# Start-up hand-over from the head chunks to the quad pipeline: earlier quad 1 transposes, an earlier third load, and narrower first-trip waits on vector, tensor and sync queues

A Trainium2 kernel in raw Bass, reviewed for correctness before it was run.

## The reference

~~~python
import numpy as np
import jax
import jax.numpy as jnp
def _softmax(x, axis=-1):
    return jax.nn.softmax(x, axis=axis)
def _gelu(x):
    return jax.nn.gelu(x, approximate=True)
def _silu(x):
    return jax.nn.silu(x)
def _sigmoid(x):
    return jax.nn.sigmoid(x)
def _layernorm(x, axis=-1, eps=1e-05):
    m = jnp.mean(x, axis=axis, keepdims=True)
    v = jnp.var(x, axis=axis, keepdims=True)
    return (x - m) / jnp.sqrt(v + eps)
def _scatter_add(tgt, idx, src, axis=0):
    return tgt.at[idx].add(src)
def _segment_sum(src, seg, n):
    return jax.ops.segment_sum(src, seg, n)
kernel_name = 'mk_cond_resid_d1_seqx_r2_babfcd'
def setup_inputs(seed: int=0):
    np.random.seed(seed)
    _w = jnp.asarray
    def _rec_inputs():
        import jax
        import jax.numpy as jnp
        _rk = jax.random.key(seed)
        x = 4.136e-05 + 0.9999 * jax.random.normal(jax.random.fold_in(_rk, 1), (128, 128, 512), jnp.float32)
        _lenS = 128 - jax.random.randint(jax.random.fold_in(_rk, 7), (128,), 0, max(1, 128 // 4) + 1, jnp.int32)
        _lenS2 = 128 - jax.random.randint(jax.random.fold_in(_rk, 8), (128,), 0, max(1, 128 // 4) + 1, jnp.int32)
        cond_1024 = -0.00499425 + 1.0058 * jax.random.normal(jax.random.fold_in(_rk, 11), (128, 512), jnp.float32)
        return (x, cond_1024)
    x, cond_1024 = _rec_inputs()
    def _L0_cond_setup():
        import jax, jax.numpy as jnp
        import numpy as np
        B, N, D, C = (32, 128, 512, 512)
        key = jax.random.key(seed)
        k1, k2, k3, k4 = jax.random.split(key, 4)
        scale = 1.0 / np.sqrt(D)
        return {'encoded_utterance': jax.random.normal(k1, (B, D), dtype=jnp.float32), 'element_embeddings': jax.random.normal(k2, (B, N, D), dtype=jnp.float32), 'weight_matrix': jax.random.normal(k3, (2 * D, C), dtype=jnp.float32) * scale, 'W_proj': jax.random.normal(k4, (D, D), dtype=jnp.float32) * scale, 'b_proj': jnp.zeros((D,), dtype=jnp.float32)}
    _L0_cond_all = _L0_cond_setup()
    _L0_cond_in = {k: v for k, v in _L0_cond_all.items() if k in ('weight_matrix', 'W_proj', 'b_proj')}
    del _L0_cond_all
    return {'x': x, 'cond_1024': cond_1024, 'L0_cond_weight_matrix': _L0_cond_in['weight_matrix'], 'L0_cond_W_proj': _L0_cond_in['W_proj'], 'L0_cond_b_proj': _L0_cond_in['b_proj']}
def reference(x, cond_1024, L0_cond_weight_matrix, L0_cond_W_proj, L0_cond_b_proj):
    import jax
    import jax.numpy as jnp
    def _L0_cond_ref(encoded_utterance, element_embeddings, weight_matrix, W_proj, b_proj):
        import jax, jax.numpy as jnp
        import numpy as np
        B, N, D, C = (32, 128, 512, 512)
        u = jax.nn.gelu(encoded_utterance @ W_proj + b_proj, approximate=False)
        W_u, W_e = (weight_matrix[:D], weight_matrix[D:])
        logits = (u @ W_u)[:, None, :] + jnp.einsum('bnd,dc->bnc', element_embeddings, W_e)
        return logits
    x = x + _L0_cond_ref(cond_1024, x, L0_cond_weight_matrix, L0_cond_W_proj, L0_cond_b_proj)
    return x
_drawn_inputs = setup_inputs
def setup_inputs(seed=0):
    import zlib
    import numpy as np
    out = dict(_drawn_inputs(seed))
    spreads = {'L0_cond_b_proj': (0.0, 0.1)}
    factors = {}
    for name, (base, spread) in spreads.items():
        noise = np.random.default_rng([zlib.crc32(name.encode()), seed]).standard_normal(out[name].shape)
        drawn = base * np.exp(spread * noise) if base else spread * noise
        out[name] = jnp.asarray(drawn.astype(out[name].dtype))
    for name, factor in factors.items():
        out[name] = (out[name] * factor).astype(out[name].dtype)
    return out
~~~

## The kernel before

This version passed the check below.

~~~python
from contextlib import ExitStack
import concourse.bass as bass
from concourse import mybir
F32 = mybir.dt.float32
F32R = mybir.dt.float32r
BF16 = mybir.dt.bfloat16
ALU = mybir.AluOpType
ACT = mybir.ActivationFunctionType
P = 128
Q = 32
NQ = P // Q
TILES_PER_CHUNK = 2
HEAD_CHUNKS = 4
QUAD = 4
WARM_UP = 6
WARM_ON = 8
def build_cond_residual(nc, x, cond, weight_matrix, w_proj, b_proj, out):
    B, N, D = x.shape
    C = weight_matrix.shape[1]
    assert B == P and D == C == 4 * P
    NJ = D // P
    NM = B // Q
    T = TILES_PER_CHUNK
    H = C // 2
    TILE = NM * P
    S = QUAD * P
    HEAD = HEAD_CHUNKS * T
    QUADS = (N - HEAD) // QUAD
    assert T == 2 and HEAD == 2 * QUAD and HEAD + QUADS * QUAD == N and QUADS % 2 == 0
    w_u_dram = weight_matrix[0:D, :].rearrange("(p j) c -> p j c", j=NJ)
    w_e_dram = weight_matrix[D:2 * D, :].rearrange("(p j) c -> p j c", j=NJ)
    w_proj_dram = w_proj.rearrange("(p j) c -> p j c", j=NJ)
    b_proj_rows = b_proj.unsqueeze(0).to_broadcast([P, D])
    x_dram = x.rearrange("(i m) n (q w) -> q i m n w", m=NM, q=NQ)
    with ExitStack() as ctx:
        def sb(name, shape, dt=F32):
            return ctx.enter_context(nc.sbuf_tensor(name, shape, dt))
        def sem(name):
            return ctx.enter_context(nc.semaphore(name))
        head_raw = sb("head_raw", [P, HEAD * TILE])
        quad_raw = [sb(f"quad_raw{s}", [P, QUAD * TILE]) for s in range(2)]
        work = [sb(f"work{s}", [P, 6 * S]) for s in range(2)]
        hi = [sb(f"hi{s}", [P, 7 * S], F32R) for s in range(2)]
        lo = [sb(f"lo{s}", [P, 7 * S], F32R) for s in range(2)]
        y = [sb(f"y{s}", [P, QUAD, C]) for s in range(2)]
        snap_rows = [sb(f"snap_rows{s}", [P, T * H]) for s in range(4)]
        snap2 = [rows[:, :].rearrange("p (t c) -> p t c", t=T) for rows in snap_rows[0:2]]
        snap5 = [rows[:, :].rearrange("p (t c) -> p t c", t=T) for rows in snap_rows[2:4]]
        w_e = sb("w_e", [P, NJ, C])
        w_hi = sb("w_hi", [P, NJ, C], F32R)
        w_lo = sb("w_lo", [P, NJ, C], F32R)
        t_hi = sb("t_hi", [P, 4, T, H], F32R)
        t_lo = sb("t_lo", [P, 4, T, H], F32R)
        w_proj_sb = sb("w_proj_sb", [P, NJ, C])
        w_u = sb("w_u", [P, NJ, C])
        cond_sb = sb("cond_sb", [B, D])
        cond_t = sb("cond_t", [P, NJ, B])
        u_t = sb("u_t", [P, NJ, B])
        bias = sb("bias", [P, C])
        bias_step = sb("bias_step", [P, H])
        ident = sb("ident", [P, P])
        zeros = sb("zeros", [P, C], BF16)
        scratch = sb("scratch", [P, 1])
        banks = [ctx.enter_context(nc.psum_tensor(f"banks{s}", [P, T, C], F32)) for s in range(4)]
        def of_chunk(bufs, c):
            return bufs[c // 2][:, c % 2 * T * S:(c % 2 + 1) * T * S].rearrange("p (t j b) -> p t j b", t=T, j=NJ)
        x_t = [of_chunk(work, c) for c in range(HEAD_CHUNKS)]
        x_hi = [of_chunk(hi, c) for c in range(HEAD_CHUNKS)]
        x_lo = [of_chunk(lo, c) for c in range(HEAD_CHUNKS)]
        t_sum = [work[n // 2][:, (4 + n % 2) * S:(5 + n % 2) * S].rearrange("p (j c) -> p j c", j=T) for n in range(4)]
        b_proj_sb, h, u = snap_rows[0], snap_rows[2], snap_rows[3]
        direct = head_raw[:, 0:T * TILE].rearrange("p (t d) -> p t d", t=T)
        direct_psum = [banks[2][:, t, :].rearrange("p (j b) -> p j b", j=NJ) for t in range(T)]
        flip_psum = banks[3][:, 1, :].rearrange("p (j b) -> p j b", j=NJ)
        h_psum = banks[3][:, 0, :]
        bias_psum = banks[3][:, 0, :]
        UP, A22, S1, S2, S3, S4 = 0, 2, 3, 4, 5, 6
        W_A22, W_S3, W_S2, W_S4 = 2, 3, 4, 5
        def slot(buf, at, count=1):
            return buf[:, at * S:(at + count) * S].rearrange("p (r b) -> p r b", b=P)
        a_up = [slot(work[s], 0, 2) for s in range(2)]
        a11 = [slot(work[s], 0) for s in range(2)]
        a12 = [slot(work[s], 1) for s in range(2)]
        a22 = [slot(work[s], W_A22) for s in range(2)]
        s3 = [slot(work[s], W_S3) for s in range(2)]
        s2 = [slot(work[s], W_S2) for s in range(2)]
        s4 = [slot(work[s], W_S4) for s in range(2)]
        def bank(n):
            return banks[n // 2][:, n % 2, :]
        a21 = bank(0).rearrange("p (r b) -> p r b", b=P)
        s1 = bank(1).rearrange("p (r b) -> p r b", b=P)
        a_bank = [bank(2).rearrange("p (t c) -> p t c", t=T), bank(6).rearrange("p (t c) -> p t c", t=T)]
        c_bank = [bank(3).rearrange("p (t c) -> p t c", t=T), bank(5).rearrange("p (t c) -> p t c", t=T)]
        b_bank = bank(4).rearrange("p (t c) -> p t c", t=T)
        left, right = slice(0, H), slice(H, C)
        upper, lower = slice(0, T), slice(T, 2 * T)
        cond_loaded = sem("cond_loaded")
        w_proj_loaded = sem("w_proj_loaded")
        b_proj_loaded = sem("b_proj_loaded")
        w_e_loaded = [sem(f"w_e_loaded{j}") for j in range(NJ)]
        direct_loaded = [sem(f"direct_loaded{t}") for t in range(T)]
        direct_flipped = sem("direct_flipped")
        direct_hi_ready = sem("direct_hi_ready")
        w_u_loaded = sem("w_u_loaded")
        head_loaded = [sem(f"head_loaded{n}") for n in range(HEAD_CHUNKS)]
        quad_loaded = [sem(f"quad_loaded{s}") for s in range(2)]
        zeros_ready = sem("zeros_ready")
        scratch_written = sem("scratch_written")
        ident_zeroed = sem("ident_zeroed")
        ident_ready = sem("ident_ready")
        cond_flipped = sem("cond_flipped")
        cond_ready = sem("cond_ready")
        h_summed = sem("h_summed")
        h_ready = sem("h_ready")
        u_ready = sem("u_ready")
        u_flipped = sem("u_flipped")
        u_t_ready = sem("u_t_ready")
        bias_summed = sem("bias_summed")
        bias_copied = sem("bias_copied")
        bias_ready = sem("bias_ready")
        w_diag_ready = sem("w_diag_ready")
        w_hi_ready = [sem(f"w_hi_ready{j}") for j in range(NJ)]
        w_lo_ready = [sem(f"w_lo_ready{j}") for j in range(NJ)]
        t_summed = sem("t_summed")
        t_hi_ready = sem("t_hi_ready")
        t_lo_ready = sem("t_lo_ready")
        turned = sem("turned")
        head_hi_ready = sem("head_hi_ready")
        direct_lo_ready = sem("direct_lo_ready")
        head_lo_ready = sem("head_lo_ready")
        multiplied = sem("multiplied")
        evacuated = sem("evacuated")
        up_turned = sem("up_turned")
        a21_turned = sem("a21_turned")
        a22_turned = sem("a22_turned")
        s1_ready = sem("s1_ready")
        s2_ready = sem("s2_ready")
        s3_ready = sem("s3_ready")
        s4_ready = sem("s4_ready")
        up_hi = sem("up_hi")
        a22_hi = sem("a22_hi")
        s1_hi = sem("s1_hi")
        s2_hi = sem("s2_hi")
        s3_hi = sem("s3_hi")
        s4_hi = sem("s4_hi")
        up_lo = sem("up_lo")
        a22_lo = sem("a22_lo")
        s1_lo = sem("s1_lo")
        s2_lo = sem("s2_lo")
        s3_lo = sem("s3_lo")
        s4_lo = sem("s4_lo")
        m1_done = sem("m1_done")
        m2_done = sem("m2_done")
        m3_done = sem("m3_done")
        m4_done = sem("m4_done")
        m5_done = sem("m5_done")
        m6_done = sem("m6_done")
        m7_done = sem("m7_done")
        a_seeded = sem("a_seeded")
        b_seeded = sem("b_seeded")
        c_seeded = sem("c_seeded")
        snap2_taken = sem("snap2_taken")
        snap5_taken = sem("snap5_taken")
        c11_out = sem("c11_out")
        c12_out = sem("c12_out")
        c21_out = sem("c21_out")
        c22_out = sem("c22_out")
        stored = [sem(f"stored{s}") for s in range(2)]
        last_stored = sem("last_stored")
        block = ctx.enter_context(nc.Block())
        LOADS = NQ * 16
        def raw_rows(buf, count):
            return buf[:, 0:count * TILE].rearrange("p (m n w) -> p m n w", m=NM, n=count)
        def head_chunk(c):
            return head_raw[:, c * T * TILE:(c + 1) * T * TILE].rearrange("p (m n w) -> p m n w", m=NM, n=T)
        def stores_before(k, p):
            return (k - p) * 8 + 16
        @block.sync
        def _(sp):
            def load_head(c):
                for q in range(NQ):
                    sp.dma_start(head_chunk(c)[Q * q:Q * (q + 1)],
                                 x_dram[q, :, :, c * T:(c + 1) * T, :]).then_inc(head_loaded[c], 16)
            def load_quad(k, p):
                for q in range(NQ):
                    sp.dma_start(raw_rows(quad_raw[p], QUAD)[Q * q:Q * (q + 1)],
                                 x_dram[q, :, :, bass.ds(HEAD + k * QUAD, QUAD), :]).then_inc(quad_loaded[p], 16)
            for t in range(T):
                sp.dma_start(direct[:, t, :], x[:, t, :]).then_inc(direct_loaded[t], 16)
            for j in range(NJ):
                sp.dma_start(w_e[:, j, :], w_e_dram[:, j, :]).then_inc(w_e_loaded[j], 16)
            sp.dma_start(cond_sb[:, :], cond).then_inc(cond_loaded, 16)
            sp.dma_start(w_proj_sb[:, :, :], w_proj_dram).then_inc(w_proj_loaded, 16)
            sp.dma_start(b_proj_sb[:, :], b_proj_rows).then_inc(b_proj_loaded, 16)
            load_head(1)
            sp.dma_start(w_u[:, :, :], w_u_dram).then_inc(w_u_loaded, 16)
            load_head(2)
            load_head(3)
            load_quad(0, 0)
            load_quad(1, 1)
            sp.wait_ge(evacuated, 2)
            sp.dma_start(out[:, 0:QUAD, :], y[0][:, :, :]).then_inc(stored[0], 16)
            sp.wait_ge(evacuated, HEAD_CHUNKS)
            sp.dma_start(out[:, QUAD:2 * QUAD, :], y[1][:, :, :]).then_inc(stored[1], 16)
            def period(k, p, load, store):
                if load:
                    sp.wait_ge(a22_turned, k + 1)
                    load_quad(k + 2, p)
                if store:
                    sp.wait_ge(c12_out, k)
                    sp.wait_ge(c11_out, k)
                    sp.wait_ge(c21_out, k)
                    sp.dma_start(out[:, bass.ds(HEAD + (k - 1) * QUAD, QUAD), :],
                                 y[1 - p][:, :, :]).then_inc(stored[1 - p], 16)
            period(0, 0, True, False)
            period(1, 1, True, True)
            with sp.Fori(1, QUADS // 2 - 1) as it:
                for p in range(2):
                    period(it * 2 + p, p, True, True)
            period(QUADS - 2, 0, False, True)
            period(QUADS - 1, 1, False, True)
            n = N - QUAD
            sp.wait_ge(c11_out, QUADS)
            sp.wait_ge(c12_out, QUADS)
            sp.dma_start(out[:, n:n + T, :], y[1][:, upper, :]).then_inc(last_stored, 16)
            sp.wait_ge(c22_out, QUADS)
            sp.dma_start(out[:, n + T:n + QUAD, right], y[1][:, lower, right]).then_inc(last_stored, 16)
            sp.wait_ge(c21_out, QUADS)
            sp.dma_start(out[:, n + T:n + QUAD, left], y[1][:, lower, left]).then_inc(last_stored, 16)
            sp.wait_ge(stored[0], 16 * (QUADS // 2 + 1))
            sp.wait_ge(stored[1], 16 * (QUADS // 2))
            sp.wait_ge(last_stored, 16 * 3)
        @block.gpsimd
        def _(pool):
            pool.memset(ident[:, :], 0.0).then_inc(ident_zeroed, 1)
            pool.wait_ge(ident_zeroed, 1)
            pool.affine_select(out=ident[:, :], in_=ident[:, :], compare_op=ALU.not_equal, fill=1.0,
                               base=0, pattern=[[-1, P]], channel_multiplier=1).then_inc(ident_ready, 1)
            b_of = w_e[:, :, :].rearrange("p (e j) (h c) -> p e h j c", e=2, h=2)
            b11, b12, b21, b22 = b_of[:, 0, 0], b_of[:, 0, 1], b_of[:, 1, 0], b_of[:, 1, 1]
            pool.wait_ge(w_diag_ready, NJ)
            pool.tensor_tensor(t_sum[0], b12, b11, ALU.subtract).then_inc(t_summed, 1)
            pool.tensor_tensor(t_sum[2], b22, b12, ALU.subtract).then_inc(t_summed, 1)
            pool.wait_ge(t_summed, 1)
            pool.tensor_tensor(t_sum[1], b22, t_sum[0], ALU.subtract).then_inc(t_summed, 1)
            pool.wait_ge(t_summed, 3)
            pool.tensor_tensor(t_sum[3], b21, t_sum[1], ALU.subtract).then_inc(t_summed, 1)
            for n in range(4):
                pool.wait_ge(t_hi_ready, n + 1)
                pool.tensor_tensor(t_lo[:, n, :, :], t_sum[n], t_hi[:, n, :, :].bitcast(F32),
                                   ALU.subtract).then_inc(t_lo_ready, 1)
            for c in range(2, HEAD_CHUNKS):
                pool.wait_ge(head_hi_ready, c)
                pool.tensor_tensor(x_lo[c], x_t[c], x_hi[c].bitcast(F32), ALU.subtract).then_inc(head_lo_ready, 1)
            def prepare(k, p):
                pool.wait_ge(up_hi, k + 1)
                pool.tensor_tensor(slot(lo[p], UP, 2), a_up[p], slot(hi[p], UP, 2).bitcast(F32),
                                   ALU.subtract).then_inc(up_lo, 1)
                pool.wait_ge(s2_ready, k + 1)
                pool.tensor_tensor(s4[p], a12[p], s2[p], ALU.subtract).then_inc(s4_ready, 1)
                pool.wait_ge(s2_hi, k + 1)
                pool.tensor_tensor(slot(lo[p], S2), s2[p], slot(hi[p], S2).bitcast(F32),
                                   ALU.subtract).then_inc(s2_lo, 1)
                pool.wait_ge(s4_hi, k + 1)
                pool.tensor_tensor(slot(lo[p], S4), s4[p], slot(hi[p], S4).bitcast(F32),
                                   ALU.subtract).then_inc(s4_lo, 1)
                pool.wait_ge(s3_hi, k + 1)
                pool.tensor_tensor(slot(lo[p], S3), s3[p], slot(hi[p], S3).bitcast(F32),
                                   ALU.subtract).then_inc(s3_lo, 1)
                pool.wait_ge(a22_hi, k + 1)
                pool.tensor_tensor(slot(lo[p], A22), a22[p], slot(hi[p], A22).bitcast(F32),
                                   ALU.subtract).then_inc(a22_lo, 1)
            prepare(0, 0)
            prepare(1, 1)
            with pool.Fori(1, QUADS // 2) as it:
                for p in range(2):
                    prepare(it * 2 + p, p)
        @block.scalar
        def _(act):
            act.wait_ge(zeros_ready, 1)
            act.activation(scratch[:, :], zeros[:, 0:1], ACT.Gelu).then_inc(scratch_written, 1)
            def head_hi(c):
                act.wait_ge(turned, c)
                act.copy(x_hi[c], x_t[c]).then_inc(head_hi_ready, 1)
            for t in range(T):
                act.wait_ge(direct_flipped, t + 1)
                act.copy(x_hi[0][:, t, :, :], direct_psum[t]).then_inc(direct_hi_ready, 1)
            for j in range(1, NJ):
                act.wait_ge(w_diag_ready, j + 1)
                act.copy(w_hi[:, j, :], w_e[:, j, :]).then_inc(w_hi_ready[j], 1)
            head_hi(1)
            for n in range(4):
                act.wait_ge(t_summed, 4)
                act.copy(t_hi[:, n, :, :], t_sum[n]).then_inc(t_hi_ready, 1)
            act.wait_ge(h_ready, 1)
            act.activation(u[:, :], h[:, :], ACT.Gelu).then_inc(u_ready, 1)
            act.wait_ge(u_flipped, 1)
            act.copy(u_t[:, :, :], flip_psum).then_inc(u_t_ready, 1)
            head_hi(2)
            head_hi(3)
            def up(k, p, first):
                act.wait_ge(up_turned, k + 1)
                if first:
                    act.wait_ge(multiplied, 2 * p + 1)
                else:
                    act.wait_ge(m2_done, k - 1)
                act.copy(slot(hi[p], UP, 2), a_up[p]).then_inc(up_hi, 1)
            def part(k, p, first, ready, source, at, used, done):
                act.wait_ge(ready, k + 1)
                if first:
                    act.wait_ge(multiplied, 2 * p + 2)
                else:
                    act.wait_ge(used, k - 1)
                act.copy(slot(hi[p], at), source).then_inc(done, 1)
            def hi_s1(k, p, first):
                part(k, p, first, s1_ready, s1, S1, m5_done, s1_hi)
            def hi_s2(k, p, first):
                part(k, p, first, s2_ready, s2[p], S2, m6_done, s2_hi)
            def hi_a22(k, p, first):
                part(k, p, first, a22_turned, a22[p], A22, m4_done, a22_hi)
            def hi_s4(k, p, first):
                part(k, p, first, s4_ready, s4[p], S4, m3_done, s4_hi)
            def hi_s3(k, p, first):
                part(k, p, first, s3_ready, s3[p], S3, m7_done, s3_hi)
            def seed_a(k, p, first):
                if first:
                    act.wait_ge(evacuated, (2, 4)[p])
                    act.wait_ge(bias_copied, 1)
                else:
                    act.wait_ge(c21_out, k - 1)
                act.copy(a_bank[p], bias[:, left].unsqueeze(1).to_broadcast([P, T, H])).then_inc(a_seeded, 1)
            def seed_c(k, p, first):
                if first:
                    act.wait_ge(evacuated, (2, 3)[p])
                    act.wait_ge(bias_ready, 1)
                else:
                    act.wait_ge(c12_out, k - 1)
                act.copy(c_bank[p], bias_step[:, :].unsqueeze(1).to_broadcast([P, T, H])).then_inc(c_seeded, 1)
            def c21(k, p):
                act.wait_ge(m4_done, k + 1)
                act.copy(y[p][:, lower, left], a_bank[p]).then_inc(c21_out, 1)
            def period(k, p, first, ahead):
                act.wait_ge(m1_done, k + 1)
                if first and p == 0:
                    act.wait_ge(evacuated, 3)
                else:
                    act.wait_ge(c11_out, k)
                act.copy(b_bank, a_bank[p]).then_inc(b_seeded, 1)
                early = first and p == 0
                if ahead:
                    seed_c(k + 1, 1 - p, early)
                    up(k + 1, 1 - p, early)
                act.wait_ge(m5_done, k + 1)
                if not first:
                    act.wait_ge(c22_out, k - 1)
                act.copy(snap5[p][:, :, :], c_bank[p]).then_inc(snap5_taken, 1)
                if not (first and p == 0):
                    c21(k - 1, 1 - p)
                if ahead:
                    seed_a(k + 1, 1 - p, early)
                    hi_s1(k + 1, 1 - p, early)
                act.wait_ge(m6_done, k + 1)
                if not first:
                    act.wait_ge(c12_out, k - 1)
                act.copy(snap2[p][:, :, :], a_bank[p]).then_inc(snap2_taken, 1)
                if ahead:
                    hi_s2(k + 1, 1 - p, early)
                    hi_a22(k + 1, 1 - p, early)
                    hi_s4(k + 1, 1 - p, early)
                    hi_s3(k + 1, 1 - p, early)
                act.wait_ge(m2_done, k + 1)
                act.wait_ge(stored[p], stores_before(k, p))
                act.copy(y[p][:, upper, left], b_bank).then_inc(c11_out, 1)
            up(0, 0, True)
            hi_a22(0, 0, True)
            hi_s1(0, 0, True)
            hi_s2(0, 0, True)
            hi_s3(0, 0, True)
            hi_s4(0, 0, True)
            seed_a(0, 0, True)
            seed_c(0, 0, True)
            period(0, 0, True, True)
            period(1, 1, True, True)
            with act.Fori(1, QUADS // 2 - 1) as it:
                for p in range(2):
                    period(it * 2 + p, p, False, True)
            period(QUADS - 2, 0, False, True)
            period(QUADS - 1, 1, False, False)
            c21(QUADS - 1, 1)
        @block.vector
        def _(dve):
            def transpose(out_, in_):
                return dve.transpose(out_, in_)
            def turn_chunk(c):
                dve.wait_ge(head_loaded[c], LOADS)
                for t in range(T):
                    last = transpose(x_t[c][:, t, :, :].rearrange("p j (i m) -> p m j i", m=NM),
                                     head_chunk(c)[:, :, t, :].rearrange("p m (k j) -> p m j k", k=Q))
                last.then_inc(turned, 1)
            def evacuate(c):
                dve.wait_ge(multiplied, c + 1)
                dve.tensor_tensor(y[c // 2][:, c % 2 * T:(c % 2 + 1) * T, :], banks[c][:, :, :],
                                  bias[:, :].unsqueeze(1).to_broadcast([P, T, C]), ALU.add).then_inc(evacuated, 1)
            def turn_quad(k, p, first):
                dve.wait_ge(quad_loaded[p], (k - p) * (LOADS // 2) + LOADS)
                rows = raw_rows(quad_raw[p], QUAD)
                high = rows[:, :, upper, :].rearrange("p m n (k j) -> p m j (n k)", k=Q)
                low = rows[:, :, lower, :].rearrange("p m n (k j) -> p m j (n k)", k=Q)
                by_block = "p (j r) (i m) -> p m j (r i)"
                if first:
                    dve.wait_ge(multiplied, 2 * p + 1)
                    dve.wait_ge(head_lo_ready, 1)
                else:
                    dve.wait_ge(s4_ready, k - 1)
                transpose(a_up[p].rearrange(by_block, r=T, m=NM), high).then_inc(up_turned, 1)
                if first and p == 0:
                    dve.wait_ge(evacuated, 1)
                else:
                    dve.wait_ge(s3_ready, k)
                transpose(a21.rearrange(by_block, r=T, m=NM), low[:, :, 0:2, :]).then_inc(a21_turned, 1)
                if first:
                    dve.wait_ge(head_lo_ready, 2)
                else:
                    dve.wait_ge(a22_lo, k - 1)
                transpose(a22[p].rearrange(by_block, r=T, m=NM), low[:, :, 2:4, :]).then_inc(a22_turned, 1)
            def combine_quad(k, p, first):
                dve.wait_ge(a21_turned, k + 1)
                dve.wait_ge(a22_turned, k + 1)
                if not (first and p == 0):
                    dve.wait_ge(s1_lo, k)
                    dve.wait_ge(s2_ready, k)
                dve.tensor_tensor(s1, a21, a22[p], ALU.add).then_inc(s1_ready, 1)
                dve.wait_ge(up_turned, k + 1)
                if not first:
                    dve.wait_ge(s3_lo, k - 1)
                dve.tensor_tensor(s3[p], a11[p], a21, ALU.subtract).then_inc(s3_ready, 1)
                dve.wait_ge(s1_hi, k + 1)
                if first:
                    dve.wait_ge(t_lo_ready, 4)
                dve.tensor_tensor(s2[p], s1, a11[p], ALU.subtract).then_inc(s2_ready, 1)
                dve.tensor_tensor(slot(lo[p], S1), s1, slot(hi[p], S1).bitcast(F32),
                                  ALU.subtract).then_inc(s1_lo, 1)
            def c12(k, p):
                dve.wait_ge(m3_done, k + 1)
                dve.wait_ge(snap2_taken, k + 1)
                dve.wait_ge(stored[p], stores_before(k, p))
                dve.tensor_tensor(y[p][:, upper, right], c_bank[p], snap2[p][:, :, :], ALU.add).then_inc(c12_out, 1)
            def c22(k, p):
                dve.wait_ge(m7_done, k + 1)
                dve.wait_ge(snap5_taken, k + 1)
                dve.tensor_tensor(y[p][:, lower, right], a_bank[p], snap5[p][:, :, :], ALU.add).then_inc(c22_out, 1)
            dve.memset(zeros[:, :], 0.0).then_inc(zeros_ready, 1)
            def add_identity(j):
                dve.wait_ge(w_e_loaded[j], 16)
                diag = w_e[:, j, :].rearrange("p (a r) -> p a r", r=NJ)[:, :, j]
                dve.tensor_tensor(diag, diag, ident[:, :], ALU.add).then_inc(w_diag_ready, 1)
            def split_direct(t):
                dve.wait_ge(direct_hi_ready, t + 1)
                dve.tensor_tensor(x_lo[0][:, t, :, :], direct_psum[t], x_hi[0][:, t, :, :].bitcast(F32),
                                  ALU.subtract).then_inc(direct_lo_ready, 1)
            def split_w(j):
                dve.wait_ge(w_hi_ready[j], 1)
                dve.tensor_tensor(w_lo[:, j, :], w_e[:, j, :], w_hi[:, j, :].bitcast(F32),
                                  ALU.subtract).then_inc(w_lo_ready[j], 1)
            dve.wait_ge(ident_ready, 1)
            add_identity(0)
            dve.wait_ge(w_diag_ready, 1)
            dve.tensor_copy(w_hi[:, 0, :], w_e[:, 0, :]).then_inc(w_hi_ready[0], 1)
            split_direct(0)
            add_identity(1)
            split_direct(1)
            add_identity(2)
            add_identity(3)
            for j in range(NJ):
                split_w(j)
            dve.wait_ge(cond_flipped, 1)
            dve.tensor_copy(cond_t[:, :, :], flip_psum).then_inc(cond_ready, 1)
            turn_chunk(1)
            dve.wait_ge(head_hi_ready, 1)
            dve.tensor_tensor(x_lo[1], x_t[1], x_hi[1].bitcast(F32), ALU.subtract).then_inc(direct_lo_ready, 1)
            dve.wait_ge(h_summed, 1)
            dve.wait_ge(b_proj_loaded, 16)
            dve.tensor_tensor(h[:, :], h_psum, b_proj_sb[:, :], ALU.add).then_inc(h_ready, 1)
            turn_chunk(2)
            turn_chunk(3)
            dve.wait_ge(bias_summed, 1)
            dve.tensor_copy(bias[:, :], bias_psum).then_inc(bias_copied, 1)
            dve.wait_ge(bias_copied, 1)
            dve.tensor_tensor(bias_step[:, :], bias_psum[:, right], bias[:, left], ALU.subtract).then_inc(bias_ready, 1)
            evacuate(0)
            evacuate(1)
            turn_quad(0, 0, True)
            combine_quad(0, 0, True)
            evacuate(2)
            evacuate(3)
            def period(k, p, first, ahead):
                if not (first and p == 0):
                    c22(k - 1, 1 - p)
                if ahead:
                    early = first and p == 0
                    turn_quad(k + 1, 1 - p, early)
                    combine_quad(k + 1, 1 - p, early)
                c12(k, p)
            period(0, 0, True, True)
            period(1, 1, True, True)
            with dve.Fori(1, QUADS // 2 - 1) as it:
                for p in range(2):
                    period(it * 2 + p, p, False, True)
            period(QUADS - 2, 0, False, True)
            period(QUADS - 1, 1, False, False)
            c22(QUADS - 1, 1)
        @block.tensor
        def _(pe):
            def warm(count):
                for _ in range(count):
                    pe.matmul(banks[3][:, 0, :], zeros[:, 0:P], zeros[:, :], start=True, stop=True)
            def flip(psum, cols, done):
                for j in range(NJ):
                    last = pe.transpose(psum[:, j, :], cols[:, j, :], ident[:, :])
                last.then_inc(done, 1)
            def by_j(rows):
                return rows.rearrange("b (p j) -> b j p", j=NJ)
            pe.wait_ge(zeros_ready, 1)
            warm(WARM_UP)
            pe.wait_ge(ident_ready, 1)
            for t in range(T):
                pe.wait_ge(direct_loaded[t], 16)
                flip(direct_psum[t], by_j(direct[:, t, :]), direct_flipped)
            warm(WARM_ON)
            def product(t, a, b, j, first=False, last=False):
                return pe.matmul(banks[0][:, t, :], a[:, t, j, :], b[:, j, :], start=first, stop=last)
            for j in range(NJ + 1):
                if j < NJ:
                    pe.wait_ge(w_hi_ready[j], 1)
                    for t in range(T):
                        if j == 0:
                            pe.wait_ge(direct_hi_ready, t + 1)
                        product(t, x_hi[0], w_hi, j, first=(j == 0))
                    for t in range(T):
                        if j == 0:
                            pe.wait_ge(direct_lo_ready, t + 1)
                        product(t, x_lo[0], w_hi, j)
                if j == NJ - 1:
                    pe.wait_ge(cond_loaded, 16)
                    flip(flip_psum, by_j(cond_sb[:, :]), cond_flipped)
                if j > 0:
                    pe.wait_ge(w_lo_ready[j - 1], 1)
                    for t in range(T):
                        last = product(t, x_hi[0], w_lo, j - 1, last=(j == NJ))
            last.then_inc(multiplied, 1)
            pe.wait_ge(cond_ready, 1)
            pe.wait_ge(w_proj_loaded, 16)
            for j in range(NJ):
                last = pe.matmul(h_psum, cond_t[:, j, :], w_proj_sb[:, j, :], start=(j == 0), stop=(j == NJ - 1))
            last.then_inc(h_summed, 1)
            def plain(c):
                for t in range(T):
                    for j in range(NJ):
                        pe.matmul(banks[c][:, t, :], x_hi[c][:, t, j, :], w_hi[:, j, :], start=(j == 0), stop=False)
                        pe.matmul(banks[c][:, t, :], x_hi[c][:, t, j, :], w_lo[:, j, :], start=False, stop=False)
                        last = pe.matmul(banks[c][:, t, :], x_lo[c][:, t, j, :], w_hi[:, j, :], start=False,
                                         stop=(j == NJ - 1))
                    yield last
            pe.wait_ge(direct_lo_ready, T + 1)
            for t, last in enumerate(plain(1)):
                if t == 0:
                    pe.wait_ge(u_ready, 1)
                    flip(flip_psum, by_j(u[:, :]), u_flipped)
            last.then_inc(multiplied, 1)
            pe.wait_ge(w_u_loaded, 16)
            pe.wait_ge(u_t_ready, 1)
            pe.wait_ge(h_ready, 1)
            for j in range(NJ):
                last = pe.matmul(bias_psum, u_t[:, j, :], w_u[:, j, :], start=(j == 0), stop=(j == NJ - 1))
            last.then_inc(bias_summed, 1)
            pe.wait_ge(head_lo_ready, 1)
            *_, last = plain(2)
            last.then_inc(multiplied, 1)
            pe.wait_ge(head_lo_ready, 2)
            pe.wait_ge(bias_ready, 1)
            *_, last = plain(3)
            last.then_inc(multiplied, 1)
            def three_passes(psum, a_hi, a_lo, b_hi, b_lo):
                for t in range(T):
                    for j in range(T):
                        pe.matmul(psum[:, t, :], a_hi[:, 2 * j + t, :], b_hi[:, j, :], start=False, stop=False,
                                  skip_group_check=True)
                        pe.matmul(psum[:, t, :], a_hi[:, 2 * j + t, :], b_lo[:, j, :], start=False, stop=False,
                                  skip_group_check=True)
                        last = pe.matmul(psum[:, t, :], a_lo[:, 2 * j + t, :], b_hi[:, j, :], start=False,
                                         stop=(j == T - 1), skip_group_check=True)
                return last
            def b_of(w, e, cols):
                return w[:, 2 * e:2 * e + 2, cols]
            def m1(k, p):
                pe.wait_ge(up_lo, k + 1)
                pe.wait_ge(a_seeded, k + 1)
                three_passes(a_bank[p], slot(hi[p], UP), slot(lo[p], UP),
                             b_of(w_hi, 0, left), b_of(w_lo, 0, left)).then_inc(m1_done, 1)
            def m5(k, p):
                pe.wait_ge(s1_lo, k + 1)
                pe.wait_ge(c_seeded, k + 1)
                three_passes(c_bank[p], slot(hi[p], S1), slot(lo[p], S1), t_hi[:, 0], t_lo[:, 0]).then_inc(m5_done, 1)
            def m4(k, p):
                pe.wait_ge(a22_lo, k + 1)
                pe.wait_ge(c22_out, k + 1)
                three_passes(a_bank[p], slot(hi[p], A22), slot(lo[p], A22), t_hi[:, 3], t_lo[:, 3]).then_inc(m4_done, 1)
            def m6(k, p):
                pe.wait_ge(s2_lo, k + 1)
                pe.wait_ge(b_seeded, k + 1)
                three_passes(a_bank[p], slot(hi[p], S2), slot(lo[p], S2), t_hi[:, 1], t_lo[:, 1]).then_inc(m6_done, 1)
            def m2(k, p):
                three_passes(b_bank, slot(hi[p], UP + 1), slot(lo[p], UP + 1),
                             b_of(w_hi, 1, left), b_of(w_lo, 1, left)).then_inc(m2_done, 1)
            def m3(k, p):
                pe.wait_ge(s4_lo, k + 1)
                pe.wait_ge(snap5_taken, k + 1)
                three_passes(c_bank[p], slot(hi[p], S4), slot(lo[p], S4),
                             b_of(w_hi, 1, right), b_of(w_lo, 1, right)).then_inc(m3_done, 1)
            def m7(k, p):
                pe.wait_ge(s3_lo, k + 1)
                pe.wait_ge(snap2_taken, k + 1)
                three_passes(a_bank[p], slot(hi[p], S3), slot(lo[p], S3), t_hi[:, 2], t_lo[:, 2]).then_inc(m7_done, 1)
            def period(k, p, first):
                m1(k, p)
                m5(k, p)
                if not first:
                    m4(k - 1, 1 - p)
                m6(k, p)
                m2(k, p)
                m3(k, p)
                m7(k, p)
            pe.wait_ge(t_lo_ready, 4)
            period(0, 0, True)
            period(1, 1, False)
            with pe.Fori(1, QUADS // 2) as it:
                for p in range(2):
                    period(it * 2 + p, p, False)
            m4(QUADS - 1, 1)
_INS = ["x", "cond_1024", "L0_cond_weight_matrix", "L0_cond_W_proj", "L0_cond_b_proj"]
def kernel(**inputs):
    import numpy as np
    import concourse.bacc as bacc
    from concourse.bass_utils import run_bass_kernel_spmd
    nc = bacc.Bacc("TRN2", target_bir_lowering=False, num_devices=1)
    arrays, args = {}, []
    for name in _INS:
        a = np.ascontiguousarray(inputs[name])
        arrays[f"in_{name}"] = a
        args.append(nc.dram_tensor(f"in_{name}", a.shape, mybir.dt.from_np(a.dtype), kind="ExternalInput").ap())
    out = nc.dram_tensor("out", inputs["x"].shape, F32, kind="ExternalOutput").ap()
    build_cond_residual(nc, *args, out)
    result = run_bass_kernel_spmd(nc, [arrays], core_ids=[0])
    return result.results[0]["out"]
~~~

## The change

The change shortens the transition from the eight head tiles to the steady Strassen-style loop. The vector engine turns quad 1 between the evacuations of chunks 2 and 3, and drops first-trip waits that its own earlier waits or the buffer layout already cover. The load of quad 2 is issued as soon as quad 0's raw rows are free. Waits on the split weight sums now ask only for the sum each product or overwrite needs.

~~~diff
--- before.py
+++ after.py
@@ -199,8 +199,10 @@
             load_quad(0, 0)
             load_quad(1, 1)
             sp.wait_ge(evacuated, 2)
             sp.dma_start(out[:, 0:QUAD, :], y[0][:, :, :]).then_inc(stored[0], 16)
+            sp.wait_ge(a22_turned, 1)
+            load_quad(2, 0)
             sp.wait_ge(evacuated, HEAD_CHUNKS)
             sp.dma_start(out[:, QUAD:2 * QUAD, :], y[1][:, :, :]).then_inc(stored[1], 16)
             def period(k, p, load, store):
                 if load:
@@ -211,9 +213,8 @@
                     sp.wait_ge(c11_out, k)
                     sp.wait_ge(c21_out, k)
                     sp.dma_start(out[:, bass.ds(HEAD + (k - 1) * QUAD, QUAD), :],
                                  y[1 - p][:, :, :]).then_inc(stored[1 - p], 16)
-            period(0, 0, True, False)
             period(1, 1, True, True)
             with sp.Fori(1, QUADS // 2 - 1) as it:
                 for p in range(2):
                     period(it * 2 + p, p, True, True)
@@ -406,23 +407,22 @@
                 rows = raw_rows(quad_raw[p], QUAD)
                 high = rows[:, :, upper, :].rearrange("p m n (k j) -> p m j (n k)", k=Q)
                 low = rows[:, :, lower, :].rearrange("p m n (k j) -> p m j (n k)", k=Q)
                 by_block = "p (j r) (i m) -> p m j (r i)"
-                if first:
-                    dve.wait_ge(multiplied, 2 * p + 1)
+                if not first:
+                    dve.wait_ge(s4_ready, k - 1)
+                elif p == 1:
                     dve.wait_ge(head_lo_ready, 1)
-                else:
-                    dve.wait_ge(s4_ready, k - 1)
                 transpose(a_up[p].rearrange(by_block, r=T, m=NM), high).then_inc(up_turned, 1)
                 if first and p == 0:
                     dve.wait_ge(evacuated, 1)
                 else:
                     dve.wait_ge(s3_ready, k)
                 transpose(a21.rearrange(by_block, r=T, m=NM), low[:, :, 0:2, :]).then_inc(a21_turned, 1)
-                if first:
+                if not first:
+                    dve.wait_ge(a22_lo, k - 1)
+                elif p == 1:
                     dve.wait_ge(head_lo_ready, 2)
-                else:
-                    dve.wait_ge(a22_lo, k - 1)
                 transpose(a22[p].rearrange(by_block, r=T, m=NM), low[:, :, 2:4, :]).then_inc(a22_turned, 1)
             def combine_quad(k, p, first):
                 dve.wait_ge(a21_turned, k + 1)
                 dve.wait_ge(a22_turned, k + 1)
@@ -435,9 +435,9 @@
                     dve.wait_ge(s3_lo, k - 1)
                 dve.tensor_tensor(s3[p], a11[p], a21, ALU.subtract).then_inc(s3_ready, 1)
                 dve.wait_ge(s1_hi, k + 1)
                 if first:
-                    dve.wait_ge(t_lo_ready, 4)
+                    dve.wait_ge(t_lo_ready, 2 * p + 2)
                 dve.tensor_tensor(s2[p], s1, a11[p], ALU.subtract).then_inc(s2_ready, 1)
                 dve.tensor_tensor(slot(lo[p], S1), s1, slot(hi[p], S1).bitcast(F32),
                                   ALU.subtract).then_inc(s1_lo, 1)
             def c12(k, p):
@@ -491,15 +491,17 @@
             evacuate(1)
             turn_quad(0, 0, True)
             combine_quad(0, 0, True)
             evacuate(2)
+            turn_quad(1, 1, True)
             evacuate(3)
             def period(k, p, first, ahead):
                 if not (first and p == 0):
                     c22(k - 1, 1 - p)
                 if ahead:
                     early = first and p == 0
-                    turn_quad(k + 1, 1 - p, early)
+                    if not early:
+                        turn_quad(k + 1, 1 - p, early)
                     combine_quad(k + 1, 1 - p, early)
                 c12(k, p)
             period(0, 0, True, True)
             period(1, 1, True, True)
@@ -622,17 +624,23 @@
                 pe.wait_ge(snap2_taken, k + 1)
                 three_passes(a_bank[p], slot(hi[p], S3), slot(lo[p], S3), t_hi[:, 2], t_lo[:, 2]).then_inc(m7_done, 1)
             def period(k, p, first):
                 m1(k, p)
+                if first:
+                    pe.wait_ge(t_lo_ready, 1)
                 m5(k, p)
                 if not first:
                     m4(k - 1, 1 - p)
+                if first:
+                    pe.wait_ge(t_lo_ready, 2)
                 m6(k, p)
                 m2(k, p)
                 m3(k, p)
+                if first:
+                    pe.wait_ge(t_lo_ready, 3)
                 m7(k, p)
+            period(0, 0, True)
             pe.wait_ge(t_lo_ready, 4)
-            period(0, 0, True)
             period(1, 1, False)
             with pe.Fori(1, QUADS // 2) as it:
                 for p in range(2):
                     period(it * 2 + p, p, False)
~~~

## The check

The check is the build for the chip, then a run in the instruction-level simulator with its race detector on. The run must end, and the outputs must be finite and agree with the reference within bounds. The ways it can end:

A. it passes
B. a data race: two accesses to the same memory (SBUF, PSUM or DRAM) that nothing orders, a PSUM bank conflict among them
C. a semaphore race: a wait that different increments can meet, or an increment or clear that is not ordered with a wait and can change what the wait sees
D. deadlock or hang: instructions wait on each other for ever, whether the build finds the cycle, the simulator stops, or the run times out
E. NaN or inf turns up in an output or on the way
F. wrong values: finite, but they differ from the reference by more than the check allows
G. a read of memory that was never written or still holds another tile's data, or an access out of bounds
H. the build refuses the kernel: no space, an operand or instruction that the hardware rules do not allow, or a check of the builder such as low-precision accumulation
I. the chip stops the program with an error

## The review, before the run

Everything that changed lies before the loops. The risk is therefore a removed first-trip wait that was the only order on a reused slot.

**Work slots, quad 0.** `a_up[0]` is `work[0]` slots 0–1, the place of `x_t[0]`. Chunk 0 goes through `direct_psum`, so nothing reads or writes `x_t[0]`, and no wait is needed.

`a22[0]` and `s3[0]` are slots 2 and 3, which hold `x_t[1]`.
- ScalarE reads it in `head_hi(1)`. VectorE waited `head_hi_ready, 1` before computing `x_lo[1]`.
- VectorE reads it itself for `x_lo[1]`, the third increment of `direct_lo_ready`. PE waits `direct_lo_ready, T + 1` before `plain(1)`, and `evacuate(1)` waits `multiplied, 2` ahead of `turn_quad(0, 0, True)`. That read is ordered by a semaphore chain.
- Of the chunks, Pool reads only `x_t[2]` and `x_t[3]`, both in `work[1]`. The old `head_lo_ready` waits were not needed for `x_t[1]`.

This is the place that deserves the least trust, and it closes.

**Work slots, quad 1.** `a_up[1]` covers `x_t[2]`. `head_lo_ready, 1` means Pool has read it, and Pool had waited `head_hi_ready, 2`, so ScalarE has read it too. `a22[1]` and later `s3[1]` cover `x_t[3]`, and `head_lo_ready, 2` is kept. The dropped `multiplied, 3` is already met by `evacuate(2)`.

**Weight sums.** `s2[0]` and `s4[0]` are `t_sum[0]` and `t_sum[1]`.
- `t_lo_ready` at 2 means Pool finished `t_lo[0]` and `t_lo[1]`, each after `t_hi_ready, n + 1`.
- The Pool reads that built `t_sum[1]` and `t_sum[3]` come before `t_summed` reaches 4, which ScalarE awaits before any `t_hi`.
- Pool writes `s4[0]` after `s2_ready`, so it inherits the order.
- `combine_quad(1, 1, True)` waits 2*1+2 = 4, which covers `t_sum[2]` and `t_sum[3]`.

On PE, `m5` uses index 0 and waits 1. `m6` uses index 1 and waits 2. `m7` uses index 2 and waits 3. The first `m4` uses index 3 and follows the wait for 4. One engine makes these increments in order.

**PSUM.** The early `a21` write for quad 1 goes to bank 0 after `s3_ready, 1`. That is after both readers of quad 0's `a21`, since `s1` precedes `s3` on VectorE. PE is then in banks 6–7 or 2–5, and ScalarE's `s1` reads are in bank 1. The next `s1` write still waits for `s1_lo` and `s2_ready`, and VectorE has seen `s1_hi` for quad 0. The seeds keep their `evacuated` thresholds, and the order of the four evacuations is unchanged.

**Hi and lo slots.** `up` and `part` still wait `multiplied` 1/2 for p=0 and 3/4 for p=1. The lo writers follow the matching hi semaphores.

**Loads and stores.** `load_quad(2, 0)` follows `a22_turned, 1`, the last transpose reading `quad_raw[0]`. Its increments take `quad_loaded[0]` from 64 to 128, and k=2 waits 2*32+64 = 128. It replaces the removed `period(0, 0, True, False)`, so no load is lost or doubled. The final counts hold: 16 stores on `stored[0]`, 15 on `stored[1]`, three last.

**Deadlock.** `turn_quad(1, 1, True)` needs `quad_loaded[1]` at 64, issued early, plus `head_lo_ready` and `s3_ready, 1`. `head_lo_ready` needs `head_hi(3)`, which needs `turned` at 3, from VectorE work already done. Nothing there needs `evacuate(3)`. SP's new wait on `a22_turned, 1` precedes `evacuated, 4`, but VectorE needs nothing from SP in between. ScalarE's wait for `evacuated, 4` comes inside its period 0, and PE `plain(3)` precedes period 0 on its queue.

**Trip counts.** `turn_quad(1)` runs once, since period 0 skips it through `early`. Period 1 has `early` false and turns quad 2 as before. Loop bodies are unchanged.

**Build and numerics.** There are no new operands, shapes or dtypes. The products and their order on PE are the same.

Chances: A 93%, B 3%, C 1%, D 1%, E 0.3%, F 0.7%, G 0.4%, H 0.4%, I 0.2%.

Forecast: A

## The result

The version passed the check. It also gave the right result on a Trainium2 chip.

## An earlier try

An earlier version of this change failed with a data race:

~~~text
RaceCondition: Single-core race (core 0)
WRITE(work0) without proper synchronization with prior op READ(work0) which is Pool instruction #13, but this WRITE is only synchronized with Pool instructions through #12.
Prior Instruction I-226 :  PL TensorTensor wait:S[t_hi_ready]>=2 out=[dt.float32r@t_lo_set+512:[[2048, 128], [1, 512]]] in=[dt.float32@work0_set+2560:[[3072, 128], [1, 512]], dt.float32@t_hi_set+512:[[2048, 128], [1, 512]]] op=AluOpType.subtract  update:S[t_lo_ready]++1
Current Instruction I-238 :  PL TensorTensor wait:S[s2_ready]>=1 out=[dt.float32@work0_set+2560:[[3072, 128], [1, 512]]] in=[dt.float32@work0_set+512:[[3072, 128], [1, 512]], dt.float32@work0_set+2048:[[3072, 128], [1, 512]]] op=AluOpType.subtract  update:S[s4_ready]++1
~~~

From that version to this one:

~~~diff
--- before.py
+++ after.py
@@ -200,6 +200,8 @@
             load_quad(1, 1)
             sp.wait_ge(evacuated, 2)
             sp.dma_start(out[:, 0:QUAD, :], y[0][:, :, :]).then_inc(stored[0], 16)
+            sp.wait_ge(a22_turned, 1)
+            load_quad(2, 0)
             sp.wait_ge(evacuated, HEAD_CHUNKS)
             sp.dma_start(out[:, QUAD:2 * QUAD, :], y[1][:, :, :]).then_inc(stored[1], 16)
             def period(k, p, load, store):
@@ -212,7 +214,6 @@
                     sp.wait_ge(c21_out, k)
                     sp.dma_start(out[:, bass.ds(HEAD + (k - 1) * QUAD, QUAD), :],
                                  y[1 - p][:, :, :]).then_inc(stored[1 - p], 16)
-            period(0, 0, True, False)
             period(1, 1, True, True)
             with sp.Fori(1, QUADS // 2 - 1) as it:
                 for p in range(2):
@@ -435,7 +436,7 @@
                 dve.tensor_tensor(s3[p], a11[p], a21, ALU.subtract).then_inc(s3_ready, 1)
                 dve.wait_ge(s1_hi, k + 1)
                 if first:
-                    dve.wait_ge(t_lo_ready, 2 * p + 1)
+                    dve.wait_ge(t_lo_ready, 2 * p + 2)
                 dve.tensor_tensor(s2[p], s1, a11[p], ALU.subtract).then_inc(s2_ready, 1)
                 dve.tensor_tensor(slot(lo[p], S1), s1, slot(hi[p], S1).bitcast(F32),
                                   ALU.subtract).then_inc(s1_lo, 1)
@@ -491,13 +492,15 @@
             turn_quad(0, 0, True)
             combine_quad(0, 0, True)
             evacuate(2)
+            turn_quad(1, 1, True)
             evacuate(3)
             def period(k, p, first, ahead):
                 if not (first and p == 0):
                     c22(k - 1, 1 - p)
                 if ahead:
                     early = first and p == 0
-                    turn_quad(k + 1, 1 - p, early)
+                    if not early:
+                        turn_quad(k + 1, 1 - p, early)
                     combine_quad(k + 1, 1 - p, early)
                 c12(k, p)
             period(0, 0, True, True)
~~~

## Which parts matter

Each of these was run through the same check:

- the change without its part at lines 215 to 414 (from `period(0, 0, True, False)`) of the kernel before: failed with a data race ("RaceCondition: Single-core race (core 0) / WRITE(quad_raw0) without proper synchronization with prior op WRITE(quad_raw0) that updates quad_loaded0 to 80, but this WRITE only waited on quad_loaded0 >= 64. Both are SDMA packets (numbered per (queue, engine) ring, over the whole run, in the order their producers registered them): prior is packets on HWDGE queue of SP (qSPDynamicHW) engines 0,1,2,3,4,5,6,7,8,9,10,11,12,13,14,15 (#31 on engine 0); current is packets on HWDGE queue of SP (qSPDynamicHW) engines 0,1,2,3,4,5,6,7,8,9,10,11,12,13,14,15 (#36 on eng")
- the change without its part at lines 421 to 439 (from `if first:`) of the kernel before: passed the check
- the change without its part at lines 629 to 634 (from `m6(k, p)`) of the kernel before: passed the check

## Why

The riskiest place is Pool's overwrite of the weight sums. `s4[0]` is `slot(work[0], W_S4)` with `W_S4` = 5 and `S` = 512, which is `work0` elements 2560 onward. `t_sum[1]` is `work[0]` slot 4 + 1 = 5, the same bytes. Pool reads them to form `t_lo[1]`, and later Pool itself writes `s4[0]` there after `pool.wait_ge(s2_ready, k + 1)`.

In the present version VectorE waits `t_lo_ready, 2 * p + 2` before it writes `s2`. For p=0 that is 2, so both `t_lo[0]` and `t_lo[1]` are complete. Pool's wait on `s2_ready` then carries that completion back to Pool. For p=1 it is 4, which covers `t_sum[2]` and `t_sum[3]` in `work[1]`.

The earlier try had `2 * p + 1`. For p=0 that is 1, enough for `s2[0]` over `t_sum[0]` but not for `s4[0]` over `t_sum[1]`. The report shows exactly this pair. The read has `wait:S[t_hi_ready]>=2` and input `work0_set+2560`; the write has `wait:S[s2_ready]>=1` and output `work0_set+2560`. Both are on Pool, so the detector does not take program order on that engine as enough. The other edits after that try concern the quad 2 load and the place of `turn_quad(1, 1, True)`, and neither touches this pair. For p=1 the count 3 by itself would not include `t_lo[3]`, but VectorE has by then also waited `head_lo_ready, 2`, which Pool increments after `t_lo[3]`, so `t_sum[3]` was covered by that other wait (not run separately).

With the part at lines 421 to 439 left out, the wait is 4 for both quads, `head_lo_ready, 2` is back before the `a22[0]` transpose, and the check still passes. So narrowing to 2 for quad 0 passes the check but is not needed for correctness, while 1 is too few there.

The sync queue is the second place. `load_quad(2, 0)` stands once, after `a22_turned, 1`, the last transpose of quad 0's raw rows. It takes the place of `period(0, 0, True, False)`, whose only work was that load. With the part at lines 215 to 414 left out, the old call stays and the load is issued twice into `quad_raw0`. The detector reports a write that takes `quad_loaded0` to 80, where the second write waited only for 64. The insertion and the deletion must go together. That part also holds the reduced waits before the `a_up` transpose, but the reported failure concerns the load alone.

For `a_up[0]`, the layout closes the dropped waits: it lies on `x_t[0]`, and chunk 0 goes through `direct_psum`. `a22[0]` and `s3[0]` lie on `x_t[1]`. VectorE waits `head_hi_ready, 1` before it reads that chunk itself, and `evacuate(1)` waits `multiplied, 2` after PE waited `direct_lo_ready, T + 1`. For quad 1 the waits `head_lo_ready, 1` and `head_lo_ready, 2` remain. Dropping `head_lo_ready, 2` there would have removed the order of `a22[1]` against Pool's read of `x_t[3]`, because `evacuate(3)` comes later. Pool's read of `x_t[2]` is also ordered through `evacuate(2)`, since PE waits `head_lo_ready, 1` before `plain(2)` (neither was run).

On PE, `m5`, `m6` and `m7` of the first period use `t_lo` indices 0, 1 and 2 and wait for 1, 2 and 3. Index 3 is first used by `m4` in the next period, after the wait for 4. Leaving out lines 629 to 634 puts the wait for 4 back in front of the first period, and that also passes. It shows the late waits are optional, not that each one is the smallest allowed.

No run here tests each remaining wait by itself, and no timing is shown, so the speed gain is not settled.

## On a chip

The version also gave the right result on a Trainium2 chip, so for that run nothing about values stays open; its speed is not shown. The Trainium skill, DMA: Bandwidth & Descriptors, says a shared DMA semaphore below its full count does not tell which bytes have landed, and the code meets this by waiting for all 64 counts of a quad's four loads and refilling only after `a22_turned`. Whether the earlier try's Pool race would give wrong values on a chip was not run.

## The review in hindsight

The forecast was right. The deciding step was in the weight-sum paragraph: "`t_lo_ready` at 2 means Pool finished `t_lo[0]` and `t_lo[1]`", followed by "Pool writes `s4[0]` after `s2_ready`, so it inherits the order." It counted two overwritten sums per quad rather than the one that the waiting instruction overwrites. That second sum is the one the earlier try left uncovered.

The load paragraph also held: "It replaces the removed `period(0, 0, True, False)`, so no load is lost or doubled." The run with that part left out failed on the doubled load.

Two things could be sharper. The review gave "the place that deserves the least trust" to `a22[0]` and `s3[0]`, while the runs show the thin margin at `t_lo_ready`. And "banks 6–7 or 2–5" is wider than the code at that moment. After `multiplied, 3`, PE works in banks 6–7 for chunk 3, then in banks 2, 3 and 4 for the first period; bank 5 waits for `m5` of quad 1. Neither affects the conclusion.

## What to carry to other kernels

When a wait is narrowed to the smallest count, list every later write that leans on it through other semaphores, not only the instruction right behind it; here one wait before `s2` also guarded Pool's later write of `s4`. Program order on one engine was not accepted by the detector for an overwrite after that engine's own read, so look for a completion that comes back through a wait. When a load is moved out of a loop prologue, check that the old call is gone and recount the semaphore.
